# A change to a kernel

A Trainium2 kernel in raw Bass. Each change is traced through the code before it is run; then its result is given, and at the end why.

## The inputs

From the reference program:

~~~python
kernel_name = 'mk_decoder_preln_d1_seqx_r2_84d666'
~~~

The reference program's inputs, by name, type and shape:

~~~text
x: float32 [16, 100, 512]
ctx_1024: float32 [16, 722, 512]
L0_attn_WQ: float32 [512, 2048]
L0_attn_bQ: float32 [2048]
L0_attn_WK: float32 [512, 512]
L0_attn_bK: float32 [512]
L0_attn_WV: float32 [512, 2048]
L0_attn_bV: float32 [2048]
L0_attn_WO: float32 [512, 512]
L0_attn_bO: float32 [512]
L0_attn_sink_scalars: float32 [64]
L0_attn_v_nulls: float32 [64, 32]
L0_xattn_Wq: float32 [512, 512]
L0_xattn_bq: float32 [512]
L0_xattn_Wk: float32 [512, 512]
L0_xattn_bk: float32 [512]
L0_xattn_Wv: float32 [512, 512]
L0_xattn_bv: float32 [512]
L0_xattn_Wo: float32 [512, 512]
L0_xattn_bo: float32 [512]
L0_ffn_w_freq_real: float32 [512, 512]
L0_ffn_w_freq_imag: float32 [512, 512]
L0_ffn_bias: float32 [512]
~~~

## The kernel

This version passes the check below. Parts that the changes do not touch are left out, as marked.

~~~python
from contextlib import ExitStack
import numpy as np
import concourse.bass as bass
import concourse.mybir as mybir
F32 = mybir.dt.float32
F32R = mybir.dt.float32r
ALU = mybir.AluOpType
ACT = mybir.ActivationFunctionType
AX = mybir.AxisListType
B, T, D, KV = 16, 100, 512, 722
DH, NH, NBR = 32, 16, 4
CC = D // 128
BRANCHES = [(16, 0), (128, 16), (128, 0), (256, 144)]
LIVE = [br for br, (high, low) in enumerate(BRANCHES) if low < T]
NL = len(LIVE)
# ... lines 16 to 26 left out
    def count(self, per, k):
        n = self.const * per + k
        return n if self.reg is None else self.reg * (self.factor * per) + n
# ... lines 30 to 48 left out
def split3(pe, out, ah, al, bh, bl, start, stop):
    pe.matmul(out, ah, bh, start=start, stop=False)
    pe.matmul(out, ah, bl, start=False, stop=False)
    return pe.matmul(out, al, bh, start=False, stop=stop)
def row_stats(dve, order, x, stats, mv, done):
    order.after(order.mark(dve.bn_stats(stats, x)))
    order.after(order.mark(dve.bn_aggr(mv, stats)))
    dve.tensor_scalar(mv[:, 1:2], mv[:, 1:2], LN_EPS, None, ALU.add).then_inc(done, 1)
def spectral_program(nc, A, M):
    with ExitStack() as ctx:
        sb = lambda n, s, d=F32: ctx.enter_context(nc.sbuf_tensor(n, s, d))
        sem = lambda n: ctx.enter_context(nc.semaphore(n))
# ... lines 61 to 70 left out
        def _(sp):
            for n, t in mats.items():
                sp.dma_start(t[:, :, :], A[n].rearrange("(c p) o -> p c o", p=128)).then_inc(loaded, 16)
        @block.tensor
        def _(pe):
# ... lines 76 to 88 left out
            for jt in range(CC):
# ... lines 90 to 92 left out
                for i, (l, r, c) in enumerate(steps):
# ... lines 94 to 98 left out
        def _(act):
            outs = [(t[:, kt, :], 1.0) for t, _ in terms for kt in range(CC)]
            outs += [(M[:, jt, :], 1.0 / D) for jt in range(CC)]
            for n, (out, scale) in enumerate(outs):
                act.wait_ge(product, n + 1)
                act.activation(out, acc[:, n % 2, :], ACT.Copy, scale=scale).then_inc(kept, 1)
def self_program(nc, A, x1_dram):
    NQ = NL * D
    NQK = NQ + D
    QB = NQK // D
    HEADS = NQK // DH
# ... lines 110 to 124 stand in the diff
        bv3, vn3, es3, k3, r3, cb = (sb(n, [128, CC]) for n in ("bv3", "vn3", "es3", "k3", "r3", "cb"))
        bvl = sb("bvl", [128, NL, CC])
        xin, xn, xres, x1 = (sb(n, [T, D]) for n in ("xin", "xn", "xres", "x1"))
        stats, mv, rstd = sb("stats", [T, 6]), sb("mv", [T, 2]), sb("rstd", [T, 1])
        xT = sb("xT", [128, CC, T])
        xTh, xTl = sb("xTh", [128, CC, T], F32R), sb("xTl", [128, CC, T], F32R)
        xsum, out3 = sb("xsum", [128, CC]), sb("out3", [128, CC])
        qk, rq, ss = sb("qk", [T, NQK]), sb("rq", [T, NQK]), sb("ss", [T, HEADS])
# ... lines 133 to 139 stand in the diff
        pp, pq = ps("pp", [128, 2, 512]), ps("pq", [128, 4, 512])
        pt, pw = ps("pt", [128, 512]), ps("pw", [128, 512])
        x_in, xres_in, x1_out = sem("x_in"), sem("xres_in"), sem("x1_out")
        setup_in, null_in = sem("setup_in"), sem("null_in")
        dve_order, pool_order = sem("dve_order"), sem("pool_order")
        staged = [sem(f"staged{r}") for r in range(RING)]
        hi_made, lo_made = sem("hi_made"), sem("lo_made")
# ... lines 147 to 151 left out
        qk_mm, qk_ready, sq_ready, roped = sem("qk_mm"), sem("qk_ready"), sem("sq_ready"), sem("roped")
        v_mm, v_ready = sem("v_mm"), sem("v_ready")
        hT_mm, hT_hi, hT_lo = sem("hT_mm"), sem("hT_hi"), sem("hT_lo")
# ... lines 155 to 161 stand in the diff
            (ident[:, :], A["ident"]), (cos[:, :], A["cos"]), (sin[:, :], A["sin"]),
            (bias_qk[:, 0:NQ], A["bQ"][0:1, 0:NQ].broadcast_to((T, NQ))),
            (bias_qk[:, NQ:NQK], A["bK"][0:1, :].broadcast_to((T, D))),
            (bias_o[:, :], A["bO"][0:1, :].broadcast_to((T, D))),
            (bv3[:, :], A["bV_cols"][:, NL * CC:]),
            (vn3[:, :], A["v_nulls_cols"][:, NL * CC:]),
            (es3[:, :], A["sinks_cols"][:, NL * CC:]),
            (sinks0, A["sinks"][0:1, 0:NL * NH]),
            (rq[0:1, 0:NQ], A["v_nulls"][0:1, 0:NQ]),
# ... lines 171 to 177 stand in the diff
            body(At(-1), cur=False, prev=False, nxt=True)
            body(At(0), cur=True, prev=False, nxt=True)
            body(At(1), cur=True, prev=True, nxt=True)
# ... lines 181 to 183 left out
            body(At(B), cur=False, prev=True, nxt=False)
        def batch_of(dram, b, n):
            i = b.const + n if b.reg is None else b.reg + (b.const + n)
# ... lines 187 to 199 stand in the diff
                    sp.dma_start(xin[:, :], batch_of(A["x"], b, 1)).then_inc(x_in, 16)
                if prev:
                    need(sp, x1_ready, b.count(1, -1))
                    sp.dma_start(xres[:, :], batch_of(A["x"], b, -1)).then_inc(xres_in, 16)
                    sp.wait_ge(x1_ready, b.count(1, 0))
                    sp.dma_start(batch_of(x1_dram, b, -1), x1[:, :]).then_inc(x1_out, 16)
            each_batch(sp, body)
            sp.wait_ge(x1_out, 16 * B)
        @block.gpsimd
        def _(pool):
            for t, a in SETUP:
                pool.dma_start(t, a).then_inc(setup_in, 16)
            pool.wait_ge(null_weights, 1)
            pool.dma_start(E[T:T + 1, :, :, :].rearrange("p h n q -> p (h n q)"),
                           E[0:1, :, :, :].rearrange("p h n q -> p (h n q)")).then_inc(null_in, 16)
            pool.wait_ge(null_values, 1)
            pool.dma_start(V[T:T + 1, :, :, :].rearrange("p h n d -> p (h n d)"),
                           V[0:1, :, :, :].rearrange("p h n d -> p (h n d)")).then_inc(null_in, 16)
# ... lines 218 to 221 left out
            def body(b, cur, prev, nxt):
# ... lines 223 to 226 left out
                if prev:
                    pool.wait_ge(xres_in, b.count(16, 0))
                    pool.tensor_tensor(xres[:, :], xres[:, :], bias_o[:, :], ALU.add).then_inc(xres_ready, 1)
                for g in range(QB + 1):
                    if cur and g < NH // 4:
                        pool.wait_ge(e_ready, b.count(NH, 4 * g + 4))
                        order.mark(pool.tensor_tensor(step[:, :], minus_half[0:1, 0:1], minus_half[0:1, 0:1], ALU.mult))
                        for br in LIVE:
                            high, low = BRANCHES[br]
                            part = E[0:T, 4 * g:4 * g + 4, br, :]
                            windows = [(-low, 1)] + ([(high - 1, -1)] if high < T else [])
                            for base, sign in windows:
# ... lines 239 to 242 left out
                                if (g, br, sign) == (NH // 4 - 1, LIVE[-1], windows[-1][1]):
# ... lines 244 to 246 left out
                    if nxt and g:
                        part = ss[:, NH * (g - 1):NH * g]
                        pool.wait_ge(ss_ready, bn.count(QB, g))
                        pool.tensor_tensor(part, part, minus_half[:, 0:NH], ALU.pow).then_inc(norm_ready, 1)
                order.finish()
# ... lines 252 to 260 stand in the diff
            act.wait_ge(sink_steps, 2)
# ... lines 262 to 267 stand in the diff
            last.then_inc(null_weights, 1)
            def body(b, cur, prev, nxt):
# ... lines 270 to 275 stand in the diff
                                       ACT.Copy).then_inc(v_ready, 1)
                    for g in range(QC // 4):
                        act.wait_ge(hT_mm, b.count(QC // 4, g + 1))
                        act.activation(qkTh[:, 4 * g:4 * g + 4, :], heads(pp[:, qk_bank(g), 0:4 * T], 4),
                                       ACT.Copy).then_inc(hT_hi, 1)
                if nxt:
                    act.wait_ge(xT_mm, bn.count(1, 1))
                    act.activation(xTh[:, :, :], heads(pt[:, 0:CC * T], CC), ACT.Copy).then_inc(xT_hi, 1)
                for g in range(QB + 1):
                    if cur and g < NH // 4:
                        for h in range(4 * g, 4 * g + 4):
                            act.wait_ge(s_mm, b.count(NH, h + 1))
                            act.activation(E[0:T, h, :, :], heads(pq[0:T, h % 4, 0:NL * T], NL), ACT.Exp).then_inc(e_ready, 1)
                    if nxt and g:
                        n = g - 1
                        if n == 0:
                            need(act, hT_mm, bn.count(QC // 4, 0))
                        act.wait_ge(qk_ready, bn.count(QB, g))
                        act.activation(rq[:, D * n:D * n + D], qk[:, D * n:D * n + D], ACT.Square).then_inc(sq_ready, 1)
# ... lines 295 to 304 stand in the diff
            then(dve.memset(V[:, :, :, :], 1.0))
            for br in range(NL):
                last = dve.tensor_tensor(V[0:1, :, br, 0:DH], heads(rq[0:1, D * br:D * br + D], NH),
                                         heads(tmp[0:1, D * br:D * br + D], NH), ALU.subtract)
                if br < NL - 1:
# ... lines 310 to 312 left out
            then(dve.tensor_tensor(cb[:, :], bvl[:, 0, :], bvl[:, 1, :], ALU.add))
            then(dve.tensor_tensor(cb[:, :], cb[:, :], bvl[:, 2, :], ALU.add))
            then(dve.tensor_scalar(cb[:, :], cb[:, :], 1.0 / NBR, None, ALU.mult))
            dve.wait_ge(sink_steps, 4)
            then(dve.tensor_tensor(k3[:, :], es3[:, :], vn3[:, :], ALU.mult))
# ... lines 318 to 324 stand in the diff
            even, odd = qk3[:, :, 0:DH:2], qk3[:, :, 1:DH:2]
            first, second = rq3[:, :, 0:half], rq3[:, :, half:DH]
            t3 = heads(tmp[:, 0:HEADS * half], HEADS)
            cos3, sin3 = (t[:, :].unsqueeze(1).broadcast_to((T, HEADS, DH // 2)) for t in (cos, sin))
            def body(b, cur, prev, nxt):
# ... lines 330 to 333 left out
                if prev:
                    dve.wait_ge(cT_mm, b.count(1, 0))
                    dve.wait_ge(out3_ready, b.count(1, 0))
                    dve.tensor_tensor(ctxT[:, :, :], heads(pt[:, 0:CC * T], CC),
                                      out3[:, :].unsqueeze(2).broadcast_to((128, CC, T)), ALU.add).then_inc(cT_ready, 1)
                if nxt:
                    need(dve, xT_mm, b.count(1, 1))
                    dve.wait_ge(rstd_ready, bn.count(1, 1))
                    dve.tensor_scalar(xn[:, :], xin[:, :], mv[:, 0:1], rstd[:, :],
                                      ALU.subtract, ALU.mult).then_inc(xn_ready, 1)
                if cur:
                    for g in range(QC // 4):
                        dve.wait_ge(hT_hi, b.count(QC // 4, g + 1))
                        dve.tensor_tensor(qkTl[:, 4 * g:4 * g + 4, :], heads(pp[:, qk_bank(g), 0:4 * T], 4),
                                          qkTh[:, 4 * g:4 * g + 4, :].bitcast(F32), ALU.subtract).then_inc(hT_lo, 1)
                if prev:
# ... lines 350 to 352 left out
                    dve.tensor_tensor(x1[:, :], pw[0:T, :], xres[:, :], ALU.add).then_inc(x1_ready, 1)
                if nxt:
                    dve.wait_ge(xT_hi, bn.count(1, 1))
                    dve.tensor_copy(xT[:, :, :], heads(pt[:, 0:CC * T], CC)).then_inc(xT_copy, 1)
                    dve.wait_ge(xT_copy, bn.count(1, 1))
                    dve.tensor_tensor(xTl[:, :, :], xT[:, :, :], xTh[:, :, :].bitcast(F32), ALU.subtract).then_inc(xT_lo, 1)
                    for n in range(QB + 1):
                        if n < QB:
                            dve.wait_ge(qk_mm, bn.count(QB, n + 1))
                            dve.tensor_tensor(qk[:, D * n:D * n + D], pp[0:T, qk_bank(n), :],
                                              bias_qk[:, D * n:D * n + D], ALU.add).then_inc(qk_ready, 1)
                        if n:
                            part = ss[:, NH * (n - 1):NH * n]
                            dve.wait_ge(sq_ready, bn.count(QB, n))
# ... lines 367 to 372 left out
                    dve.tensor_reduce(xsum[:, :], xT[:, :, :], AX.X, ALU.add).then_inc(sum_ready, 1)
                    dve.wait_ge(norm_ready, bn.count(QB, QB))
# ... lines 375 to 380 left out
                    dve.tensor_tensor(second, second, t3, ALU.add).then_inc(roped, 1)
                if cur:
                    dve.wait_ge(v3_mm, b.count(1, 1))
                    then(dve.tensor_tensor(out3[:, :], pw[:, 0:CC], k3[:, :], ALU.add))
                    then(dve.tensor_tensor(out3[:, :], out3[:, :], r3[:, :], ALU.mult))
                    dve.tensor_tensor(out3[:, :], out3[:, :], cb[:, :], ALU.add).then_inc(out3_ready, 1)
                    dve.wait_ge(roped, b.count(1, 1))
                    dve.wait_ge(pv_mm, b.count(1, 1))
                    pv = pq[0:T, :, 0:PV].rearrange("p k (n d) -> p k n d", d=DH + 1)
                    then(dve.tensor_scalar(rden[:, :].rearrange("p (k n) -> p k n", k=4), pv[:, :, :, DH],
                                           float(NBR), None, ALU.mult))
                    then(dve.reciprocal(rden[:, :], rden[:, :]))
                    t4 = tmp[:, :].rearrange("p (k n d) -> p k n d", k=4, d=DH)
                    n4 = HK * NL
                    for k in range(4):
                        ins = dve.tensor_tensor(t4[:, k], pv[:, k, :, 0:DH],
                                                rden[:, n4 * k:n4 * k + n4].unsqueeze(2).broadcast_to((T, n4, DH)), ALU.mult)
                        ins.then_inc(pv_used, 1)
                    dve.wait_ge(pv_used, b.count(4, 4))
                    t5 = tmp[:, :].rearrange("p (h n d) -> p n h d", h=NH, n=NL)
                    c3 = heads(ctxr[:, :], NH)
                    then(dve.tensor_tensor(c3, t5[:, 0], t5[:, 1], ALU.add))
                    dve.tensor_tensor(c3, c3, t5[:, 2], ALU.add).then_inc(ctx_ready, 1)
                order.finish()
# ... lines 405 to 411 stand in the diff
                    if cur:
                        if br < 2:
# ... lines 414 to 422 stand in the diff
                        for c in range(CC):
                            last = pe.transpose(pt[:, T * c:T * c + T], ctxr[:, 128 * c:128 * c + 128], ident[0:T, 0:T])
                        last.then_inc(cT_mm, 1)
                if cur:
                    pe.wait_ge(roped, b.count(1, 1))
                    for g in range(QC // 4):
                        if g < 2:
                            pe.wait_ge(v_ready, b.count(NL, 2 + g))
                        else:
                            pe.wait_ge(hT_lo, b.count(QC // 4, g - 1))
                        for i in range(4):
                            last = pe.transpose(pp[:, qk_bank(g), T * i:T * i + T],
                                                rq[:, 128 * (4 * g + i):128 * (4 * g + i) + 128], ident[0:T, 0:T])
                        last.then_inc(hT_mm, 1)
                if prev:
                    pe.wait_ge(cT_ready, b.count(1, 0))
                    for c in range(CC):
                        last = pe.matmul(pw[0:T, :], ctxT[:, c, :], WO[:, c, :], start=c == 0, stop=c == CC - 1)
# ... lines 441 to 449 left out
                for n in range(QB):
                    if cur:
                        for h in range(4 * n, 4 * n + 4):
                            if h < 4:
                                need(pe, pv_used, b.count(4, 0))
                            else:
                                pe.wait_ge(e_ready, b.count(NH, h - 3))
                            rows, g = slice(DH * (h % 4), DH * (h % 4) + DH), h // 4
                            q = lambda t: t[rows, g:NL * 4:4, :]
                            k = lambda t: t[rows, NL * 4 + g, :]
                            split3(pe, heads(pq[0:T, h % 4, 0:NL * T], NL), k(qkTh), k(qkTl), q(qkTh), q(qkTl),
                                   True, True).then_inc(s_mm, 1)
                    if nxt:
# ... lines 463 to 466 left out
                        else:
                            pe.wait_ge(qk_ready, bn.count(QB, n - 1))
                        cols = slice(D * n, D * n + D)
                        for c in range(CC):
                            last = split3(pe, pp[0:T, qk_bank(n), :], xTh[:, c, :], xTl[:, c, :],
                                          WqkH[:, c, cols], WqkL[:, c, cols], c == 0, c == CC - 1)
                        last.then_inc(qk_mm, 1)
                if cur:
                    pe.wait_ge(sum_ready, b.count(1, 1))
# ... lines 476 to 491 stand in the diff
class Tile:
    REST = 4 * T - 3 * 128
    def __init__(self, i):
# ... lines 495 to 497 left out
        self.rows = 4 * self.REST if self.rest else 128
        self.dims = 128 if self.rest else 2 * DH
    def blocks(self):
        if self.rest:
            return [(DH * g, slice(self.REST * g, self.REST * (g + 1)), 3 * DH, g, slice(T - self.REST, T))
                    for g in range(4)]
        out = []
        for n in range(2):
            h = self.t + n
            lo, hi = max(128 * self.t, T * h), min(128 * self.t + 128, T * h + T)
            out.append((DH * n, slice(lo - 128 * self.t, hi - 128 * self.t), DH * h, self.g, slice(lo - T * h, hi - T * h)))
        return out
def cross_program(nc, A, M, x1_dram, out_dram):
    NT = 13
    STEPS = [[Tile(i) for i in range(NT)][2 * s:2 * s + 2] for s in range(7)]
    TILES = [t for s in STEPS for t in s]
    KC = 6
    HALF = 3 * 128
    HALVES = [(0, HALF), (HALF, KV - HALF)]
    KEY0 = [128 * k for k in range(KC - 1)] + [KV - 128]
    SPLIT = 150
    RING = 4
# ... lines 520 to 526 stand in the diff
        ps = lambda n, s: ctx.enter_context(nc.psum_tensor("ca_" + n, s, F32))
        sem = lambda n: ctx.enter_context(nc.semaphore("ca_" + n))
        chunks = lambda t, n: t.rearrange("p (c d) -> p c d", c=n)
        WkH, WkL, WvH, WvL = (sb(n, [128, CC, D], F32R) for n in ("WkH", "WkL", "WvH", "WvL"))
# ... lines 531 to 533 left out
        bq, bk, bv = (sb(n, [128, CC]) for n in ("bq", "bk", "bv"))
# ... lines 535 to 541 left out
        V = [sb(f"V{p}", [128, KC, D]) for p in range(2)]
        QH, QL = sb("QH", [128, CC, 4 * T], F32R), sb("QL", [128, CC, 4 * T], F32R)
        REST = Tile.REST
        RH, RL = (sb(n, [128, 5 * 4 * REST], F32R) for n in ("RH", "RL"))
        S = [sb(f"S{r}", [128, KV]) for r in range(RING)]
        E = [sb(f"E{r}", [128, KV]) for r in range(RING)]
        W = [sb(f"W{r}", [128, KV]) for r in range(2)]
        top = [sb(f"top{r}", [128, TOPK]) for r in range(RING)]
# ... lines 550 to 556 left out
        xT = sb("xT", [128, CC, T])
        pS, pT = ps("pS", [128, 1024]), ps("pT", [128, 1024])
        pO, pF, pX = ps("pO", [128, 512]), ps("pF", [128, 2, 512]), ps("pX", [128, 512])
# ... lines 560 to 571 left out
        q_mm, q_ready, q_hi, q_lo = sem("q_mm"), sem("q_ready"), sem("q_hi"), sem("q_lo")
# ... lines 573 to 577 left out
        SETUP = [(WqT[:, :, :], A["WqT"].rearrange("(c p) o -> p c o", p=128)),
# ... lines 579 to 601 left out
        def tiles_at(s, b, par, tiles, prev, nxt):
# ... lines 603 to 609 left out
            if s < 6:
                coming = [(b, par, t) for t in STEPS[s + 1]] if tiles else []
            else:
                coming = [(nb, np_, t) for t in STEPS[0]] if nxt else []
# ... lines 614 to 618 left out
        def slices(s, part, b, par, tiles, nxt):
            if s == 0:
                return [(b, par, n) for n in PLAN[s][part]] if tiles else []
            return [(b.next(), 1 - par, n) for n in PLAN[s][part]] if nxt else []
        block = ctx.enter_context(nc.Block())
        @block.sync
        def _(sp):
            for t, a in SETUP:
                sp.dma_start(t, a).then_inc(setup_in, 16)
            for u, (w, _, _, c) in enumerate(WSPLIT):
                sp.dma_start(E[u % 4][:, 0:D] if u < 4 else S[u % 4][:, 0:D], w[128 * c:128 * c + 128, :]).then_inc(w_in, 16)
            def load_context(b, half):
                k0, kn = HALVES[half]
                i = b.const + 1 if b.reg is None else b.reg * b.factor + (b.const + 1)
                for piece in range(2):
                    need(sp, ctx_hi, b.next().count(4, 2 * half + piece))
                    need(sp, ctx_lo, b.next().count(4, 2 * half + piece))
                    src = A["ctxT"][bass.ds(i, 1), 256 * piece:256 * piece + 256, k0:k0 + kn]
                    sp.dma_start(raw[:, :, 0:kn], src.rearrange("o (c p) k -> p (o c) k", p=128)).then_inc(ctx_in, 16)
# ... lines 638 to 647 stand in the diff
            sp.sem_inc(x2_free, 16)
            each_batch(sp, body)
            sp.wait_ge(x2_free, 16 * B + 16)
        @block.gpsimd
        def _(pool):
            for t in (QH[:, :, :], QL[:, :, :], RH[:, :], RL[:, :]):
# ... lines 654 to 657 left out
            def key_low(bn, pn, n):
                half, _, g = SLICES[n]
# ... lines 660 to 662 left out
                pool.tensor_tensor(KL[pn][:, g, k0:k0 + kn], K32[:, 0:kn],
                                   KH[pn][:, g, k0:k0 + kn].bitcast(F32), ALU.subtract).then_inc(k_lo, 1)
            def context_low(bn, piece):
                kn, cs = HALVES[piece // 2][1], slice(2 * (piece % 2), 2 * (piece % 2) + 2)
                if piece % 2 == 0:
                    need(pool, kv_mm, bn.count(NSL, 7 * (piece // 2)))
                pool.wait_ge(ctx_hi, bn.count(4, piece + 1))
                pool.tensor_tensor(cL[:, cs, 0:kn], raw[:, :, 0:kn], cH[:, cs, 0:kn].bitcast(F32),
                                   ALU.subtract).then_inc(ctx_lo, 1)
            def body(b, par, tiles, prev, nxt):
                bn, pn = b.next(), 1 - par
                for s in range(7):
                    cur, last, coming = tiles_at(s, b, par, tiles, prev, nxt)
                    for tb, tp, t in last:
                        r = ring(t, tp)
                        pool.wait_ge(f_ready, tb.count(NT, t.i + 1))
                        pool.tensor_tensor(E[r][0:t.rows, :], E[r][0:t.rows, :], S[r][0:t.rows, :],
                                           ALU.subtract).then_inc(p_ready, 1)
# ... lines 681 to 683 left out
                    if s == 3 and prev:
                        pool.wait_ge(xn2_ready, b.count(1, 0))
                        pool.tensor_tensor(x2[:, :], x2[:, :], bias_f[:, :], ALU.add).then_inc(x2f_ready, 1)
                    if s == 4 and nxt:
# ... lines 688 to 690 left out
                        pool.tensor_tensor(xb[pn][:, :], xin[:, :], bias_o[:, :], ALU.add).then_inc(xb_ready, 1)
# ... lines 692 to 699 left out
        def _(pe):
            pe.wait_ge(setup_in, 16 * len(SETUP))
# ... lines 702 to 707 left out
            def project(bn, pn, n):
# ... lines 709 to 713 left out
                for c in range(CC):
                    if kind == "K":
                        cols = slice(128 * k, 128 * k + 128)
# ... lines 717 to 727 left out
            def score(tb, tp, t):
                if t.i == 0:
                    pe.wait_ge(q_lo, tb.count(5, 5))
                if t.t == 0 or t.rest:
                    pe.wait_ge(k_lo, tb.count(8, 5 + min(t.g, 3)))
                need(pe, s_ready, tb.count(NT, t.i))
                parts = [(slice(0, 512 - SPLIT), slice(SPLIT, 512)), (slice(512 - SPLIT, KV), slice(512, KV + SPLIT))]
                for keys, cols in parts:
                    out = pS[0:t.rows, cols]
                    if t.rest:
                        for g in range(4):
                            rows = slice(t.rows * g, t.rows * g + t.rows)
                            last = split3(pe, out, RH[:, rows], RL[:, rows], KH[tp][:, g, keys], KL[tp][:, g, keys],
                                          g == 0, g == 3)
                    else:
                        rows = slice(128 * t.t, 128 * t.t + 128)
                        last = split3(pe, out, QH[:, t.g, rows], QL[:, t.g, rows],
                                      KH[tp][:, t.g, keys], KL[tp][:, t.g, keys], True, True)
                last.then_inc(s_mm, 1)
# ... lines 747 to 770 left out
            def output_T(tb, tp, t):
                pe.wait_ge(o_ready, tb.count(NT, t.i + 1))
                settle(pe)
                pe.transpose(pO[0:t.dims, 256:256 + t.rows], On[0:t.rows, 0:t.dims],
                             ident[0:t.rows, 0:t.rows]).then_inc(ot_mm, 1)
            def body(b, par, tiles, prev, nxt):
                bn = b.next()
                for s in range(7):
                    cur, last, coming = tiles_at(s, b, par, tiles, prev, nxt)
                    if s == 1 and prev:
                        pe.wait_ge(ot_ready, b.count(NT, 0))
                        for c in range(CC):
                            ins = pe.matmul(pX[0:T, :], ctxT[:, c, :], WoT[:, c, :], start=c == 0, stop=c == CC - 1)
# ... lines 784 to 787 left out
                    if s == 4 and prev:
                        pe.wait_ge(x2T_ready, b.count(1, 0))
                        for c in range(CC):
                            ins = pe.matmul(pX[0:T, :], xT[:, c, :], M[:, c, :], start=c == 0, stop=c == CC - 1)
                        ins.then_inc(f_mm, 1)
                    if coming and s < 6:
                        score(*coming[0])
                    for x in late_tile(s, b, par, tiles, prev):
                        values(*x)
                    for x in slices(s, 0, b, par, tiles, nxt):
                        project(*x)
                    if last:
# ... lines 800 to 808 stand in the diff
                        pe.wait_ge(xn1_ready, bn.count(1, 1))
# ... lines 810 to 817 stand in the diff
                        pe.wait_ge(x1T_ready, bn.count(1, 1))
                        for o in range(CC):
                            for c in range(CC):
# ... lines 821 to 827 stand in the diff
        def _(act):
            for u, (_, wh, _, c) in enumerate(WSPLIT):
                src = E[u % 4] if u < 4 else S[u % 4]
                act.wait_ge(w_in, 16 * len(WSPLIT))
                act.activation(wh[:, c, :], src[:, 0:D], ACT.Copy).then_inc(w_hi, 1)
            act.wait_ge(setup_in, 16 * len(SETUP))
            act.wait_ge(w_lo, len(WSPLIT))
            act.wait_ge(zeroed, 5)
            def context_high(bn, piece):
                kn, cs = HALVES[piece // 2][1], slice(2 * (piece % 2), 2 * (piece % 2) + 2)
                if piece % 2 == 0:
                    need(act, kv_mm, bn.count(NSL, 7 * (piece // 2)))
                act.wait_ge(ctx_in, bn.count(64, 16 * (piece + 1)))
                act.activation(cH[:, cs, 0:kn], raw[:, :, 0:kn], ACT.Copy).then_inc(ctx_hi, 1)
            def keep(bn, pn, n):
                half, kind, k = SLICES[n]
                act.wait_ge(kv_mm, bn.count(NSL, n + 1))
                if kind == "V":
                    scale = tail_keys[:, 0:1] if k == KC - 1 else 1.0
                    act.activation(V[pn][:, k, :], pF[:, n % 2, :], ACT.Copy, scale=scale).then_inc(kv_out, 1)
# ... lines 848 to 851 left out
                act.activation(K32[:, 0:kn], pF[:, n % 2, 0:kn], ACT.Identity,
                               bias=bk[:, k:k + 1]).then_inc(kv_out, 1)
                act.wait_ge(kv_out, bn.count(NSL, n + 1))
                act.activation(KH[pn][:, k, k0:k0 + kn], K32[:, 0:kn], ACT.Copy).then_inc(k_hi, 1)
# ... lines 856 to 870 left out
            def keep_scores(tb, tp, t):
                ob, oi = before(tb, t, RING)
                need(act, p_ready, ob.count(NT, oi + 1))
                act.wait_ge(s_mm, tb.count(NT, t.i + 1))
                act.activation(S[ring(t, tp)][0:t.rows, :], scores[0:t.rows, :], ACT.Copy).then_inc(s_ready, 1)
            def keep_weights_T(tb, tp, t):
                need(act, o_mm, tb.count(NT, t.i))
                act.wait_ge(pt_mm, tb.count(NT, t.i + 1))
                act.activation(PT[:, :, 0:t.rows], chunks(pT[:, 0:KC * 128], KC)[:, :, 0:t.rows],
                               ACT.Copy).then_inc(pt_ready, 1)
            def normalise(tb, tp, t):
# ... lines 882 to 885 left out
                act.activation(On[0:t.rows, 0:t.dims], pO[0:t.rows, 0:t.dims], ACT.Copy,
                               scale=rZ[0:t.rows, r:r + 1]).then_inc(o_ready, 1)
            def place_output(tb, tp, t):
                if t.i == 0:
                    need(act, y_mm, tb.count(1, 0))
                act.wait_ge(ot_mm, tb.count(NT, t.i + 1))
                for p, cols, to, g, q in t.blocks():
                    ins = act.activation(ctxT[to:to + DH, g, q], pO[p:p + DH, 256 + cols.start:256 + cols.stop], ACT.Copy)
                ins.then_inc(ot_ready, 1)
            def body(b, par, tiles, prev, nxt):
                bn, pn = b.next(), 1 - par
                for s in range(7):
                    cur, last, coming = tiles_at(s, b, par, tiles, prev, nxt)
# ... lines 899 to 906 stand in the diff
                        act.activation(chunks(RH[3 * DH:128, :], 4)[:, :, 0:REST], xT[3 * DH:128, :, T - REST:T],
                                       ACT.Copy).then_inc(q_hi, 1)
                    for x in cur:
                        exps(*x)
                    if s == 3 and prev:
                        act.wait_ge(x2T_mm, b.count(1, 0))
                        act.activation(xT[:, :, :], chunks(pX[:, 0:CC * T], CC), ACT.Copy).then_inc(x2T_ready, 1)
                    if s in (1, 4) and nxt:
                        context_high(bn, 2 * (s // 3) + 1)
                    if coming and s < 6:
                        keep_scores(*coming[0])
                    for x in late_tile(s, b, par, tiles, prev):
                        normalise(*x)
                    for x in slices(s, 0, b, par, tiles, nxt):
                        keep(*x)
                    if last:
# ... lines 923 to 945 stand in the diff
            order = Order(dve, dve_order)
            dve.wait_ge(setup_in, 16 * len(SETUP))
            dve.tensor_copy(xT[:, :, :], bv[:, :].unsqueeze(2).broadcast_to((128, CC, T))).then_inc(zeroed, 1)
            for u, (_, wh, wl, c) in enumerate(WSPLIT):
                src = E[u % 4] if u < 4 else S[u % 4]
                dve.wait_ge(w_hi, u + 1)
                dve.tensor_tensor(wl[:, c, :], src[:, 0:D], wh[:, c, :].bitcast(F32), ALU.subtract).then_inc(w_lo, 1)
            dve.wait_ge(bias_mm, 1)
            dve.tensor_tensor(bias_o[:, :], pX[0:T, :], bias_o[:, :], ALU.add).then_inc(bias_ready, 1)
            def body(b, par, tiles, prev, nxt):
                bn, pb = b.next(), b.next(-1)
# ... lines 957 to 966 stand in the diff
                        need(dve, z_ready, ob.count(NT, oi + 1))
                        dve.wait_ge(s_ready, tb.count(NT, t.i + 1))
                        settle(dve)
                        order.after(max(order.n - 2, 0))
                        n_of[t.i] = order.mark(dve.max(top[r][rows, 0:8], S[r][rows, :]))
                    for tb, tp, t in cur:
                        r, rows = ring(t, tp), slice(0, t.rows)
# ... lines 974 to 976 left out
                    for k in range(TOPK // 8):
                        for tb, tp, t in cur:
                            r, rows, w = ring(t, tp), slice(0, t.rows), W[(t.i + tp) % 2]
# ... lines 980 to 983 left out
                        for tb, tp, t in cur:
                            r, rows, w = ring(t, tp), slice(0, t.rows), W[(t.i + tp) % 2]
# ... lines 986 to 996 left out
                        if k == 0:
                            for tb, tp, t in last:
                                r, rows = ring(t, tp), slice(0, t.rows)
# ... lines 1000 to 1004 left out
                                dve.wait_ge(x_in, bn.count(16, 16))
                                row_stats(dve, order, xin[:, :], stats[:, :], mv[:, :], var1_ready)
                        if k == 1 and s == 4 and prev:
# ... lines 1008 to 1019 stand in the diff
                                              ALU.subtract).then_inc(q_lo, 1)
                        if k == 2 and s == 1 and prev:
                            dve.wait_ge(y_mm, b.count(1, 0))
                            dve.wait_ge(xb_ready, b.count(1, 0))
                            dve.wait_ge(x2_free, b.count(16, 0))
                            dve.tensor_tensor(x2[:, :], pX[0:T, :], xb[1 - par][:, :], ALU.add).then_inc(x2_ready, 1)
                            dve.wait_ge(x2_ready, b.count(1, 0))
                            settle(dve)
                        if k == 2 and s == 2 and prev:
                            need(dve, x1T_mm, b.count(1, 1) if nxt or tiles else b.count(1, 0))
                            dve.wait_ge(rstd2_ready, b.count(1, 0))
                            dve.tensor_scalar(xn[:, :], x2[:, :], mv[:, 0:1], rstd[:, :],
                                              ALU.subtract, ALU.mult).then_inc(xn2_ready, 1)
                        if k == 2 and s == 4 and nxt:
                            need(dve, x2T_mm, b.count(1, 0))
                            dve.wait_ge(rstd1_ready, bn.count(1, 1))
                            dve.tensor_scalar(xn[:, :], xin[:, :], mv[:, 0:1], rstd[:, :],
                                              ALU.subtract, ALU.mult).then_inc(xn1_ready, 1)
                order.finish()
            each_batch(dve, body)
def program(nc, A, out):
# ... lines 1041 to 1045 left out
def kernel(**inputs):
# ... lines 1047 to 1050 left out
    cols = lambda v: np.ascontiguousarray(v.reshape(-1, 128).T)
# ... lines 1052 to 1075 left out
    A = {k: nc.dram_tensor("in_" + k, v.shape, F32, kind="ExternalInput").ap() for k, v in arrays.items()}
# ... lines 1077 to 1080 left out
~~~

## The check

Each version is built for the chip and then run in the instruction-level simulator with its race detector on. The run must end, and the outputs must be finite and agree with the reference within bounds. A version can fail by a data race, a semaphore race, a deadlock, NaN or inf, wrong values, a read of memory that it has not written, or a refusal by the build. The simulator fills memory that was never written with NaN and refuses most reads of bytes that still belong to an earlier tile. The race detector takes semaphore waits and drains, with what follows from them, as order. Queue order serves between TensorE's matmuls and transposes, except in the row-tile case below; on another engine it does not order a compute instruction's write after an earlier compute instruction's read, whatever the distance. It also counts as data races, when nothing orders them, two engines on one PSUM bank and 32-partition quadrant, reads included; two matmuls from different row tiles of one tiling mode into one bank and quadrant; and two Pool instructions in which different Q7 cores both read or both write the same 16 partitions, the cores being counted from each operand's start partition. A wait on an engine's compute instruction covers its earlier compute instructions. Most reads of SBUF or PSUM bytes last written under another tensor's name are refused, padding included.

## Change 1, to the kernel above

~~~diff
--- before.py
+++ after.py
@@ -110,15 +110,16 @@
     QC = NQK // 128
     HK = 4
     PV = HK * NL * (DH + 1)
-    RING = 4
+    RING = NH * NL * T // D
+    SV = 2
     with ExitStack() as ctx:
         sb = lambda n, s, d=F32: ctx.enter_context(nc.sbuf_tensor("sa_" + n, s, d))
         ps = lambda n, s: ctx.enter_context(nc.psum_tensor("sa_" + n, s, F32))
         sem = lambda n: ctx.enter_context(nc.semaphore("sa_" + n))
         heads = lambda t, n: t.rearrange("p (h d) -> p h d", h=n)
         WqkH, WqkL = sb("WqkH", [128, CC, NQK], F32R), sb("WqkL", [128, CC, NQK], F32R)
-        Wv, WO = sb("Wv", [128, CC, NBR * D]), sb("WO", [128, CC, D])
-        stage = sb("stage", [128, RING, D])
+        WvH, WvL = sb("WvH", [128, CC, SV * D], F32R), sb("WvL", [128, CC, SV * D], F32R)
+        Wv, WO = sb("Wv", [128, CC, (NBR - SV) * D]), sb("WO", [128, CC, D])
         ident = sb("ident", [128, 128])
         cos, sin = sb("cos", [T, DH // 2]), sb("sin", [T, DH // 2])
         bias_qk, bias_o = sb("bias_qk", [T, NQK]), sb("bias_o", [T, D])
@@ -133,7 +134,7 @@
         minus_half, step = sb("minus_half", [T, HEADS]), sb("step", [1, 1])
         tmp = sb("tmp", [T, NQ])
         qkTh, qkTl = sb("qkTh", [128, QC, T], F32R), sb("qkTl", [128, QC, T], F32R)
-        E = sb("E", [T + 1, NH, NL, T])
+        E = sb("E", [128, NH, NL, T])
         V = sb("V", [T + 1, NH, NL, DH + 1])
         rden = sb("rden", [T, NH * NL])
         ctxr, ctxT = sb("ctxr", [T, D]), sb("ctxT", [128, CC, T])
@@ -155,7 +156,11 @@
         s_mm, e_ready, masked = sem("s_mm"), sem("e_ready"), sem("masked")
         pv_mm, pv_used, ctx_ready = sem("pv_mm"), sem("pv_used"), sem("ctx_ready")
         cT_mm, cT_ready, y_mm, x1_ready = sem("cT_mm"), sem("cT_ready"), sem("y_mm"), sem("x1_ready")
-        UNITS = [(c, n) for c in range(CC) for n in range(QB)]
+        piece = lambda n: slice(D * n, D * n + D)
+        UNITS = [(A["WQ"] if n < NL else A["WK"], piece(n if n < NL else 0), WqkH, WqkL, c, piece(n))
+                 for c in range(CC) for n in range(QB)]
+        UNITS += [(A["WV"], piece(n), WvH, WvL, c, piece(n)) for c in range(CC) for n in range(SV)]
+        stage = [E[:, :, :, :].rearrange("p h n q -> p (h n q)")[:, piece(u)] for u in range(RING)]
         sinks0, tanh0, exp0 = (qk[0:1, 64 * n:64 * n + NH * NL] for n in range(3))
         SETUP = [
             (WO[:, :, :], A["WO"].rearrange("(c p) o -> p c o", p=128)),
@@ -171,7 +176,7 @@
             (tmp[0:1, 0:NQ], A["bV"][0:1, 0:NQ]),
         ]
         SETUP += [(bvl[:, n, :], A["bV_cols"][:, CC * n:CC * n + CC]) for n in range(NL)]
-        SETUP += [(Wv[:, c, :], A["WV"][128 * c:128 * c + 128, :]) for c in range(CC)]
+        SETUP += [(Wv[:, c, :], A["WV"][128 * c:128 * c + 128, SV * D:]) for c in range(CC)]
         v_bank, qk_bank = (lambda br: br % 2), (lambda n: (n + 1) % 2)
         block = ctx.enter_context(nc.Block())
         def each_batch(eng, body):
@@ -187,13 +192,11 @@
             return dram[bass.ds(i, 1)].rearrange("o t d -> (o t) d")
         @block.sync
         def _(sp):
-            for u, (c, n) in enumerate(UNITS):
+            for u, (w, cols, _, _, c, _) in enumerate(UNITS):
                 if u >= RING:
                     sp.wait_ge(hi_made, u - RING + 1)
                     sp.wait_ge(lo_made, u - RING + 1)
-                rows = slice(128 * c, 128 * c + 128)
-                src = A["WQ"][rows, D * n:D * n + D] if n < NL else A["WK"][rows, :]
-                sp.dma_start(stage[:, u % RING, :], src).then_inc(staged[u % RING], 16)
+                sp.dma_start(stage[u % RING], w[128 * c:128 * c + 128, cols]).then_inc(staged[u % RING], 16)
             def body(b, cur, prev, nxt):
                 if nxt:
                     need(sp, xn_ready, b.count(1, 1))
@@ -252,9 +255,9 @@
             each_batch(pool, body)
         @block.scalar
         def _(act):
-            for u, (c, n) in enumerate(UNITS):
+            for u, (_, _, high, _, c, to) in enumerate(UNITS):
                 act.wait_ge(staged[u % RING], 16 * (u // RING + 1))
-                act.activation(WqkH[:, c, D * n:D * n + D], stage[:, u % RING, :], ACT.Copy).then_inc(hi_made, 1)
+                act.activation(high[:, c, to], stage[u % RING], ACT.Copy).then_inc(hi_made, 1)
             act.wait_ge(setup_in, 16 * len(SETUP))
             act.activation(tanh0, sinks0, ACT.Tanh).then_inc(sink_steps, 1)
             act.activation(r3[:, :], es3[:, :], ACT.Tanh).then_inc(sink_steps, 1)
@@ -262,6 +265,7 @@
             act.activation(exp0, tanh0, ACT.Exp).then_inc(sink_steps, 1)
             act.activation(es3[:, :], r3[:, :], ACT.Exp).then_inc(sink_steps, 1)
             act.wait_ge(sink_steps, 4)
+            act.wait_ge(lo_made, len(UNITS))
             for br in range(NL):
                 w = exp0[:, NH * br:NH * br + NH].unsqueeze(2).broadcast_to((1, NH, T))
                 last = act.activation(E[0:1, :, br, :], w, ACT.Copy)
@@ -270,6 +274,8 @@
                 bn = b.next()
                 if cur:
                     need(act, pv_mm, b.count(1, 0))
+                    if not prev:
+                        act.wait_ge(null_in, 32)
                     for br in range(NL):
                         act.wait_ge(v_mm, b.count(NL, br + 1))
                         act.activation(V[0:T, :, br, 0:DH], heads(pp[0:T, v_bank(br), :], NH),
@@ -295,10 +301,10 @@
             each_batch(act, body)
         @block.vector
         def _(dve):
-            for u, (c, n) in enumerate(UNITS):
+            for u, (_, _, high, low, c, to) in enumerate(UNITS):
                 dve.wait_ge(hi_made, u + 1)
-                dve.tensor_tensor(WqkL[:, c, D * n:D * n + D], stage[:, u % RING, :],
-                                  WqkH[:, c, D * n:D * n + D].bitcast(F32), ALU.subtract).then_inc(lo_made, 1)
+                dve.tensor_tensor(low[:, c, to], stage[u % RING], high[:, c, to].bitcast(F32),
+                                  ALU.subtract).then_inc(lo_made, 1)
             order = Order(dve, dve_order)
             then = lambda ins: order.after(order.mark(ins))
             dve.wait_ge(setup_in, 16 * len(SETUP))
@@ -318,7 +324,6 @@
             then(dve.scalar_tensor_tensor(k3[:, :], bv3[:, :], float(T), k3[:, :], ALU.mult, ALU.add))
             then(dve.tensor_scalar(r3[:, :], es3[:, :], float(T), float(NBR), ALU.add, ALU.mult))
             then(dve.reciprocal(r3[:, :], r3[:, :]))
-            dve.wait_ge(null_in, 32)
             order.finish()
             half = DH // 2
             qk3, rq3 = heads(qk[:, :], HEADS), heads(rq[:, :], HEADS)
@@ -405,7 +410,7 @@
             each_batch(dve, body)
         @block.tensor
         def _(pe):
-            pe.wait_ge(lo_made, len(UNITS))
+            pe.wait_ge(lo_made, CC * QB)
             def body(b, cur, prev, nxt):
                 bn = b.next()
                 for br in range(NL):
@@ -414,9 +419,15 @@
                             pe.wait_ge(qk_ready, b.count(QB, QB - br))
                         else:
                             pe.wait_ge(v_ready, b.count(NL, br - 1))
+                        if not prev and br == 0:
+                            pe.wait_ge(lo_made, len(UNITS))
                         for c in range(CC):
-                            last = pe.matmul(pp[0:T, v_bank(br), :], xT[:, c, :], Wv[:, c, D * br:D * br + D],
-                                             start=c == 0, stop=c == CC - 1)
+                            if br < SV:
+                                last = split3(pe, pp[0:T, v_bank(br), :], xTh[:, c, :], xTl[:, c, :],
+                                              WvH[:, c, piece(br)], WvL[:, c, piece(br)], c == 0, c == CC - 1)
+                            else:
+                                last = pe.matmul(pp[0:T, v_bank(br), :], xT[:, c, :], Wv[:, c, piece(br - SV)],
+                                                 start=c == 0, stop=c == CC - 1)
                         last.then_inc(v_mm, 1)
                     if br == 1 and prev:
                         pe.wait_ge(ctx_ready, b.count(1, 0))
@@ -476,16 +487,18 @@
                     need(pe, x1_ready, b.count(1, 0))
                     for o in range(CC):
                         for c in range(CC):
-                            last = pe.matmul(pw[:, o:o + 1], Wv[:, c, NQ + 128 * o:NQ + 128 * o + 128],
+                            last = pe.matmul(pw[:, o:o + 1], Wv[:, c, NQ - SV * D + 128 * o:NQ - SV * D + 128 * o + 128],
                                              xsum[:, c:c + 1], start=c == 0, stop=c == CC - 1)
                     last.then_inc(v3_mm, 1)
                 if cur:
                     pe.wait_ge(v_ready, b.count(NL, NL))
                     pe.wait_ge(masked, b.count(1, 1))
+                    if not prev:
+                        pe.wait_ge(null_in, 32)
                     for h in range(NH):
                         for br in range(NL):
                             at = ((h % HK) * NL + br) * (DH + 1)
-                            last = pe.matmul(pq[0:T, h // HK, at:at + DH + 1], E[:, h, br, :], V[:, h, br, :],
+                            last = pe.matmul(pq[0:T, h // HK, at:at + DH + 1], E[0:T + 1, h, br, :], V[:, h, br, :],
                                              start=True, stop=True)
                     last.then_inc(pv_mm, 1)
             each_batch(pe, body)
@@ -520,7 +533,7 @@
     SLICES = [(half, kind, n) for half in range(2) for kind, n in
               [("K", g) for g in range(4)] + [("V", 3 * half + k) for k in range(3)]]
     NSL = len(SLICES)
-    PLAN = [([12, 13], []), ([], [0, 1]), ([2, 3], [4]), ([5, 6], []), ([], [7, 8]), ([9], [10]), ([11], [])]
+    PLAN = [([12, 13], []), ([], [0, 1]), ([2], [3]), ([4, 5], [6]), ([], [7, 8]), ([9], [10]), ([11], [])]
     assert [n for a, b in PLAN[1:] + PLAN[:1] for n in a + b] == list(range(NSL))
     with ExitStack() as ctx:
         sb = lambda n, s, d=F32: ctx.enter_context(nc.sbuf_tensor("ca_" + n, s, d))
@@ -638,10 +651,10 @@
             def body(b, par, tiles, prev, nxt):
                 if nxt:
                     load_context(b, 0)
-                    load_context(b, 1)
                     need(sp, xn1_ready, b.count(1, 1))
                     need(sp, xb_ready, b.count(1, 1))
                     sp.dma_start(xin[:, :], batch_of(x1_dram, b, 1)).then_inc(x_in, 16)
+                    load_context(b, 1)
                 if prev:
                     sp.wait_ge(out_ready, b.count(1, 0))
                     sp.dma_start(batch_of(out_dram, b, -1), x2[:, :]).then_inc(x2_free, 16)
@@ -800,9 +813,7 @@
                         weights_T(*last[0])
                     for x in late_tile(s, b, par, tiles, prev):
                         output_T(*x)
-                    if coming and s == 6:
-                        score(*coming[0])
-                    if len(coming) > 1:
+                    if s < 6 and len(coming) > 1:
                         score(*coming[1])
                     if s == 5 and nxt:
                         need(pe, out_ready, b.count(1, 0))
@@ -810,8 +821,14 @@
                         transposed(xn, x1T_mm)
                     if last:
                         values(*last[0])
+                    if s == 6 and coming:
+                        score(*coming[0])
                     if len(last) > 1:
                         weights_T(*last[1])
+                    if s == 6 and coming:
+                        score(*coming[1])
+                    if s == 5 and last:
+                        output_T(*last[0])
                     for x in slices(s, 1, b, par, tiles, nxt):
                         project(*x)
                     if s == 5 and nxt:
@@ -821,7 +838,7 @@
                                 ins = pe.matmul(pX[:, T * o:T * o + T], WqT[:, c, 128 * o:128 * o + 128], xT[:, c, :],
                                                 start=c == 0, stop=c == CC - 1)
                         ins.then_inc(q_mm, 1)
-                    if last:
+                    if s != 5 and last:
                         output_T(*last[0])
             each_batch(pe, body)
         @block.scalar
@@ -899,8 +916,12 @@
                     for x in last:
                         exps_left(*x)
                     if s == 6 and nxt:
+                        act.wait_ge(q_mm, bn.count(1, 1))
+                        for c in range(CC):
+                            act.activation(xT[:, c, :], pX[:, T * c:T * c + T], ACT.Identity,
+                                           bias=bq[:, c:c + 1]).then_inc(q_ready, 1)
                         need(act, s_mm, b.count(NT, NT))
-                        act.wait_ge(q_ready, bn.count(1, 1))
+                        act.wait_ge(q_ready, bn.count(CC, CC))
                         for h in range(4):
                             rows = slice(DH * h, DH * h + DH)
                             act.activation(QH[rows, :, T * h:T * h + T], xT[rows, :, :], ACT.Copy).then_inc(q_hi, 1)
@@ -923,23 +944,29 @@
                         keep_weights_T(*last[0])
                     for x in late_tile(s, b, par, tiles, prev):
                         place_output(*x)
-                    if s in (0, 3) and nxt:
-                        context_high(bn, 2 * (s // 3))
-                    if coming and s == 6:
-                        keep_scores(*coming[0])
-                    if len(coming) > 1:
+                    if s == 0 and nxt:
+                        context_high(bn, 0)
+                    if s < 6 and len(coming) > 1:
                         keep_scores(*coming[1])
                     if s == 5 and nxt:
                         act.wait_ge(x1T_mm, bn.count(1, 1))
                         act.activation(xT[:, :, :], chunks(pX[:, 0:CC * T], CC), ACT.Copy).then_inc(x1T_ready, 1)
                     if last:
                         normalise(*last[0])
+                    if s == 6 and coming:
+                        keep_scores(*coming[0])
                     if len(last) > 1:
                         keep_weights_T(*last[1])
+                    if s == 6 and coming:
+                        keep_scores(*coming[1])
+                    if s == 5 and last:
+                        place_output(*last[0])
                     for x in slices(s, 1, b, par, tiles, nxt):
                         keep(*x)
-                    if last:
+                    if s != 5 and last:
                         place_output(*last[0])
+                    if s == 3 and nxt:
+                        context_high(bn, 2)
             each_batch(act, body)
         @block.vector
         def _(dve):
@@ -957,10 +984,6 @@
                 for s in range(7):
                     cur, last, coming = tiles_at(s, b, par, tiles, prev, nxt)
                     n_of = {}
-                    if s == 6 and nxt:
-                        dve.wait_ge(q_mm, bn.count(1, 1))
-                        dve.tensor_tensor(xT[:, :, :], chunks(pX[:, 0:CC * T], CC),
-                                          bq[:, :].unsqueeze(2).broadcast_to((128, CC, T)), ALU.add).then_inc(q_ready, 1)
                     for tb, tp, t in cur:
                         r, rows = ring(t, tp), slice(0, t.rows)
                         ob, oi = before(tb, t, RING)
@@ -1008,12 +1031,12 @@
                             dve.wait_ge(f_mm, b.count(1, 0))
                             dve.wait_ge(x2f_ready, b.count(1, 0))
                             dve.tensor_tensor(x2[:, :], pX[0:T, :], x2[:, :], ALU.add).then_inc(out_ready, 1)
-                        if k == 0 and s == 6 and nxt:
-                            lows = [(QH, QL, slice(DH * h, DH * h + DH), h) for h in range(4)]
-                            for i, (qh, ql, rows, h) in enumerate(lows):
-                                dve.wait_ge(q_hi, bn.count(5, i + 1))
-                                dve.tensor_tensor(ql[rows, :, T * h:T * h + T], xT[rows, :, :],
-                                                  qh[rows, :, T * h:T * h + T].bitcast(F32), ALU.subtract).then_inc(q_lo, 1)
+                        if k == 1 and s == 6 and nxt:
+                            for h in range(4):
+                                rows, cols = slice(DH * h, DH * h + DH), slice(T * h, T * h + T)
+                                dve.wait_ge(q_hi, bn.count(5, h + 1))
+                                dve.tensor_tensor(QL[rows, :, cols], xT[rows, :, :], QH[rows, :, cols].bitcast(F32),
+                                                  ALU.subtract).then_inc(q_lo, 1)
                             dve.wait_ge(q_hi, bn.count(5, 5))
                             dve.tensor_tensor(chunks(RL[3 * DH:128, :], 4)[:, :, 0:REST], xT[3 * DH:128, :, T - REST:T],
                                               chunks(RH[3 * DH:128, :], 4)[:, :, 0:REST].bitcast(F32),
~~~

### Trace

1. Hunks in order.
 - Self: `RING` becomes `NH * NL * T // D`, and `stage` becomes slices of `E`. `WvH`/`WvL` are added and `Wv` shrinks. `E` gets 128 partitions. `UNITS` holds tuples.
 - The `Wv` load starts at column `SV * D`. The sp/act/dve unit loops are rewritten.
 - Act gains waits on `lo_made` and `null_in`; dve loses its `null_in` wait.
 - PE waits `CC * QB`, later all units. V for br<2 goes through `split3`. `Wv` indices shift. PE gains a `null_in` wait and reads `E[0:T + 1]`.
 - Cross: `PLAN` is redistributed and the sp xin load comes before `load_context(b, 1)`. PE/act order changes at s=5 and s=6. The q bias moves from dve to act with four `q_ready` increments, `context_high(bn, 2)` goes to the end of s=3, and the QL writes move from k==0 to k==1.

2. Shapes. LIVE drops (256,144), so NL=3, NQ=1536, NQK=2048, QB=4, QC=16. E's row is 16·3·100=4800 floats and RING=9. The last slice is 4096:4608, inside 4800. UNITS has 16+8=24 entries. Units 0..15 cover WQ pieces 0..2 and WK for each c; units 16..23 cover WV pieces 0 and 1. `cols` and `to` agree with the old addressing.

3. Space, in bytes per partition.
 - Wqk pair 65536; Wv pair 32768 (98304); Wv 16384 (114688); WO 8192 (122880); ident 512 and cos/sin 128 (123520).
 - Biases 10240 (133760); small columns and bvl 144 (133904); xin..x1 8192 (142096); stats/mv/rstd 36 (142132).
 - xT trio 4800 and xsum/out3 32 (146964); qk, rq, ss 16640 (163604); minus_half/step 260 (163864); tmp 6144 (170008).
 - qkTh/L 12800 (182808); E 19200 (202008); V 6336 (208344); rden, ctxr, ctxT 3840 (212184).
 - The limit is about 208 KiB, leaving about 650 bytes; rounding the small tensors to 32 bytes costs about 230. Does `M` (8192) live beside these? The lines of `program` that would tell are left out. This stays an open risk.

4. Ring trips. At u=0..8 sp issues without waiting. At u=9 it waits hi_made≥1 and lo_made≥1, then writes slot 0. At u=23 it waits 15 on both and writes slot 5, last used by unit 14. Act waits `staged[u % RING]` at 16·(u//9+1): 16 for u=8, 32 for u=9, 48 for u=18. Each slot has one DMA in flight, so no increments mix.

5. Does the null-weight write to `E[0:1]` hit stage readers? Act waits lo_made≥24. Dve's 24th subtraction follows hi_made≥24, so act's own reads and the DMA writes are complete too. The write to row T follows `null_weights`, hence the same point.

6. Removed dve `null_in` wait: who relied on it?
 - Act writes V[0:T] and E[0:T] while the null DMAs read row 0. The first such write is in body(At(0)), with cur true and prev false, and `act.wait_ge(null_in, 32)` stands before it. Both DMAs give exactly 32.
 - PE's first read of row T is in the same body and has its own wait.
 - Dve overwrites `qk`, which holds `exp0`, in body(-1) after qk_mm. PE issues those matmuls after act's xTh copy, later on act than the exp0 reads, and a wait on that copy covers them.
 - rq is overwritten by act after qk_ready, later on dve than its V subtraction. The V memset is ordered through null_values, the pool DMA and null_in. All users are covered.

7. V projection. br=0 and br=1 use `xTh`, `xTl`, `WvH`, `WvL`, all F32R as in the QK product. Are xTh/xTl overwritten early? In body b act's new xTh write waits for `xT_mm` of the next batch. The transposes are in omitted PE lines; the printed V loop precedes everything from `roped` onward. If they stand in 441–449, as the omission suggests, that wait covers the V reads, and xTl follows xT_hi. PE waits lo_made≥16 for Q/K and ≥24 before the first V. br=2 uses `piece(0)` of Wv, source columns 1024:1536. The fourth branch starts at 1536-1024=512, source column 1536. Values agree.

8. PE reads `E[0:T + 1, h, br, :]` against V with 101 partitions. K matches, and rows 101..127 holding staged weights are not read.

9. PLAN. The assertion sequence is 0..13. Slices 0..6 end in s=3 part 1. `context_high(bn, 2)` needs kv_mm≥7 and now follows `keep(6)`, so at the old place act would have waited for its own later keep; moved, it does not. PE's matching order is 4,5 then 6, and `pF[:, n % 2]` alternates the same way. Pool's placement of context_low is left out. A pool blocked there waits for act's end of s=3. The x2f_ready is issued before it and is consumed by dve only at s=4, and p_ready for s=3 is issued before too, so no cycle shows.

10. Sp: the xin load waits for xn1/xb of the previous load, both from the earlier body at s=4. Half 1 then waits ctx_hi/lo 2 and 3 (plus batch offset). Act's piece 3 at s=4 waits for a DMA that needs ctx_hi 3 from the end of s=3. This advances.

11. q bias on act. After q_mm, four Identity activations read pX columns T·c with `bq[:, c:c + 1]`, legal as for bk, and setup_in was awaited. q_ready reaches 4 per batch and act waits `bn.count(CC, CC)` before reading xT. Earlier xT readers are the q matmuls, covered by q_mm. Where `prev` is true, the next pX write by PE, at s=1, waits for ot_ready from act instructions after these reads; after body(At(-1)) it is the x1 transposes at s=5, behind PE's q_lo wait in score(0). Dve reads xT after q_hi, which covers the xT writes.

12. QL at k==1: PE's first new score waits q_lo 5. It comes after weights_T(last[0]) and values(last[0]), which need f_ready and p_ready. Dve's q_hi wait needs act's QH copies, issued before act's cur exps and gated by q_mm and s_mm at NT (tile 12 scored at s=5). No ring closes. PE at s=6 runs values(10), score(0), weights_T(11), score(1). Act runs normalise(10), keep_scores(0), keep_weights_T(11), keep_scores(1). The second score's s_ready comes from keep_scores(0). In body(-1) last is empty and both scores still run.

13. s=5: output_T(8) now waits o_ready from normalise(8), earlier in act's stream. place_output sits before keep(10) on act just as output_T sits before project(10) on PE. The final guarded calls skip s=5, so tile 8 is counted once.

14. Weighing: the riskiest new access is act and the null DMA writing E over staged weights, closed by `act.wait_ge(lo_made, len(UNITS))`, with `null_in` waits on act and PE behind it. The remaining doubt is SBUF space if M coexists with the self part, plus unseen pool lines. No fault is found in the printed lines, so the forecast is that it passes.

Verdict before the run: it passes the check (chance of passing: 80 in 100).

### Result

The version passed the check.

## Why change 1 passed

A near version failed with a data race:

~~~text
RaceCondition: Single-core race (core 0)
WRITE(sa_V) without proper synchronization with prior op READ(sa_V) that updates sa_null_in to 32, but this WRITE only waited on sa_null_in >= 0. The prior op is SDMA packets on SWDGE queue 0 (qPoolDynamic) engines 0,1,2,3,4,5,6,7,8,9,10,11,12,13,14,15 (#21 on engine 0).
Prior Instruction I-173 :  PL DMACopy wait:S[sa_null_values]>=1 out=[dt.float32@sa_V_set+158400:[[1584, 1], [99, 16], [1, 99]]] in=[dt.float32@sa_V_set:[[1584, 1], [99, 16], [1, 99]]] queue=qPoolDynamic mode=Copy oob_is_err=True cce_op=AluOpType.bypass single_packet=False ant_dge_precooked=False  update:S[sa_null_in]+=16
[cut]
~~~

From that version to this one:

~~~diff
--- before.py
+++ after.py
@@ -275,4 +275,6 @@
                 if cur:
                     need(act, pv_mm, b.count(1, 0))
+                    if not prev:
+                        act.wait_ge(null_in, 32)
                     for br in range(NL):
                         act.wait_ge(v_mm, b.count(NL, br + 1))
~~~

The weakest place was row 0 of `V` and `E`. Pool DMAs copy `V[0:1]` and `E[0:1]` to row T, while act later overwrites `V[0:T]` and `E[0:T]`.

In the earlier passing kernel `dve.wait_ge(null_in, 32)` stood before dve's batches. Act's V write waits for `v_mm`, and PE's V projection waits for dve's `qk_ready`, so the DMA's end was carried to act. This change removes that wait. PE's new `null_in` wait stands only before the matmuls of `E` with `V`, after the V projection, so it does not order act's write.

The near version lacks only `if not prev:` / `act.wait_ge(null_in, 32)`. Its message names I-173, whose `in` is row 0 of V and whose `out` is at 158400 = 100·1584, row T, and a WRITE(sa_V) that "only waited on sa_null_in >= 0". The writer's id is cut; the two lines that mend it stand on act, whose only printed write of `V` is the `V[0:T, :, br, 0:DH]` activation.

The rule, from the skill's DMA page, is that only the full increment shows a DMA's data landed. The two DMAs add 16 each, so 32 covers both. The wait stands in the first body with `cur` true, before the V writes and the later E writes.

On a chip. No chip run of this version is shown, and a pass in the simulator leaves that open.

The trace in hindsight. The forecast was right. Step 6 decided it: it asked who had relied on the removed wait and found act's V and E writes. Step 14 ranks the `lo_made` line first and puts `null_in` "behind it"; the near run broke on `null_in`.

Step 9 is false in "act would have waited for its own later keep". `context_high` waits for `kv_mm` at 7, which follows `project(6)`; keep raises `kv_out`, and keep(4), the last user of that `pF` half, already stood earlier on act.

Steps 7, 9, 11, 12 and 13 rest partly on left-out lines: the self transposes, pool's placement, `tiles_at` and the cross batches. The pass settles the space doubt of steps 3 and 14, and shows no fault from those lines in the simulator.

To carry over. When a one-time semaphore wait is moved off an engine, list every engine that writes what the awaited DMA reads as well as those that read or overwrite its output, and find for each the wait before its first such access.
